# A change to a kernel

A Trainium2 kernel in raw Bass. Each change is traced through the code before it is run; then its result is given, and at the end why.

## The kernel

This version passes the check below. Parts that the changes do not touch are left out, as marked.

~~~python
from contextlib import ExitStack
import concourse.bass as bass
from concourse import mybir
from concourse.alu_op_type import AluOpType as ALU
F32 = mybir.dt.float32
F16 = mybir.dt.float16
BF16 = mybir.dt.bfloat16
U32 = mybir.dt.uint32
I32 = mybir.dt.int32
ACT = mybir.ActivationFunctionType
X_AXIS = mybir.AxisListType.X
RMAX = bass.bass_isa.ReduceOp.absmax
N = 625
D = 512
R = 125
NT = N // R
KC = D // 128
# ... lines 18 to 25 left out
    B = Buffers()
    B.I = I
    def sb(name, shape, dt):
        return ctx.enter_context(nc.sbuf_tensor(name, shape, dt))
    def sem(name):
        return ctx.enter_context(nc.semaphore(name))
    B.x = sb("x", [R, NT, D], F32)
    B.xn_full = sb("xn", [128, NT * D], F32)
    B.xn = B.xn_full[0:R, :].rearrange("p (j d) -> p j d", j=NT)
    B.xnT = sb("xnT", [128, KC * N], F32)
    B.ident = sb("ident", [128, 128], F32)
    B.iota_h = sb("iota_h", [R, N], F16)
    B.iota_f = sb("iota_f", [R, N], F32)
    B.ones = sb("ones", [128, 128], F32)
    B.zero = sb("zero", [128, 512], BF16)
    B.srci = sb("srci", [R, ET], I32)
    B.w = sb("w", [R, ET], F32)
    B.srcf = sb("srcf", [R, ET], F32)
    B.dstf = sb("dstf", [R, ET], F32)
    B.cnt = sb("cnt", [R, NT, N], F32)
    B.wdeg = sb("wdeg", [R, NT], F32)
    B.stats = sb("ln_stats_sb", [R, NT, 6], F32)
    B.mv = sb("ln_mv", [R, NT, 2], F32)
    B.var = sb("ln_var_sb", [R, NT], F32)
    B.root = sb("ln_root", [R, NT], F32)
    B.rstd = sb("ln_rstd_sb", [R, NT], F32)
    B.bank = [ctx.enter_context(nc.psum_tensor(f"bank{i}", [128, 512], F32)) for i in range(8)]
    B.ln_stats, B.ln_aggr, B.ln_rstd, B.ln_norm, B.ln_turn, B.ln_xnT, B.ln_var, B.ln_sqrt = [
        sem(n) for n in ("ln_stats", "ln_aggr", "ln_rstd", "ln_norm", "ln_turn", "ln_xnT", "ln_var", "ln_sqrt")]
    B.ln_calls = 0
    return B
def load_constants(nc, B):
    I = B.I
    with ExitStack() as ctx:
        loaded = ctx.enter_context(nc.semaphore("const_loaded"))
        block = ctx.enter_context(nc.Block())
        @block.sync
        def _(sp):
            sp.dma_start(B.x[:], I["x"].rearrange("(j p) d -> p j d", p=R)).then_inc(loaded, 16)
            sp.dma_start(B.ident[:], I["c_ident"]).then_inc(loaded, 16)
            sp.wait_ge(loaded, 32)
        @block.vector
        def _(dve):
            nc.vector.memset(B.ones[:], 1.0)
            nc.vector.memset(B.zero[:], 0.0)
        @block.gpsimd
        def _(pool):
            nc.gpsimd.iota(B.iota_f[:], [[1, N]], base=0, channel_multiplier=0,
                           allow_small_or_imprecise_dtypes=True)
            nc.gpsimd.iota(B.iota_h[:], [[1, N]], base=0, channel_multiplier=0,
                           allow_small_or_imprecise_dtypes=True)
# ... lines 77 to 107 left out
        def _(pe):
            for j in range(NT):
                pe.wait_ge(B.ln_norm, base + j + 1)
                for c in range(KC):
                    t = nc.tensor.transpose(B.bank[j][:, c * R:(c + 1) * R],
                                            B.xn[:, j, c * 128:(c + 1) * 128], B.ident[0:R, 0:R])
                t.then_inc(B.ln_turn, 1)
        @block.scalar
        def _(act):
            act.wait_ge(B.ln_var, call + 1)
            nc.scalar.activation(B.root[:], B.var[:], ACT.Sqrt).then_inc(B.ln_sqrt, 1)
            for j in range(NT):
                act.wait_ge(B.ln_turn, base + j + 1)
                nc.scalar.copy(B.xnT[:].rearrange("p (c n) -> p c n", c=KC)[:, :, j * R:(j + 1) * R],
                               B.bank[j][:, 0:KC * R].rearrange("p (c n) -> p c n", c=KC)).then_inc(B.ln_xnT, 1)
def count_edges(nc, ctx, B):
    I = B.I
    def sb(name, shape, dt):
        return here.enter_context(nc.sbuf_tensor(name, shape, dt))
    def sem(name):
        return nc.alloc_semaphore(name)
    (loaded, cast, wsplit, hot_ready, hot_used, wcols, done) = [
        sem("cnt_" + n) for n in "loaded cast wsplit hot_ready hot_used wcols done".split()]
    evac = sem("cnt_evac")
    S = N + 3
# ... lines 133 to 139 left out
        block = here.enter_context(nc.Block())
# ... lines 141 to 143 left out
        def _(sp):
            for dst, name in ((B.srci, "src"), (dsti, "dst"), (B.w, "edge_weight")):
                sp.dma_start(dst[:], I[name].rearrange("(p k) -> p k", p=R)).then_inc(loaded, 16)
# ... lines 147 to 195 left out
def chebyshev(nc, ctx, B):
    I = B.I
    K = I["L0_gnn_weight"].shape[0]
    def sb(name, shape, dt):
        return here.enter_context(nc.sbuf_tensor(name, shape, dt))
    def sem(name):
        return nc.alloc_semaphore(name)
# ... lines 203 to 206 left out
    w_loaded = (w_loaded0, w_loaded1)
    xnT = B.xnT[:].rearrange("p (c n) -> p c n", c=KC)
    with ExitStack() as here:
        wk = sb("cheb_w", [128, 2, KC, D], F32)
        bias = sb("cheb_bias", [1, D], F32)
# ... lines 212 to 219 left out
        block = here.enter_context(nc.Block())
        @block.sync
        def _(sp):
            sp.dma_start(bias[:], I["L0_gnn_bias"].rearrange("(a d) -> a d", a=1)).then_inc(bias_loaded, 16)
            for i, k in enumerate(reversed(range(K))):
                if i >= 2:
                    sp.wait_ge(w_used, i - 1)
                sp.dma_start(wk[:, i % 2], I["L0_gnn_weight"][k].rearrange("(c p) n -> p c n", p=128)
                             ).then_inc(w_loaded[i % 2], 16)
# ... lines 229 to 276 left out
        def _(act):
            act.wait_ge(dinv_step, 3)
            nc.scalar.activation(root[:], deg[:], ACT.Sqrt).then_inc(root_done, 1)
# ... lines 280 to 322 left out
def route_expert(nc, ctx, B):
    I = B.I
    EX = I["L0_ffn_Wg"].shape[1]
    def sb(name, shape, dt):
        return here.enter_context(nc.sbuf_tensor(name, shape, dt))
    def sem(name):
        return nc.alloc_semaphore(name)
# ... lines 330 to 333 left out
    xnT = B.xnT[:].rearrange("p (c n) -> p c n", c=KC)
    with ExitStack() as here:
# ... lines 336 to 344 left out
        score = sb("route_score", [1, EX], F32)
        total_e = sb("route_total_e", [1, 1], F32)
        inv = sb("route_inv", [1, 1], F32)
        best = sb("route_best", [1, 8], F32)
        pick = sb("route_pick", [1, 8], U32)
        gate = sb("route_gate", [1, 1], F32)
        gates = sb("route_gates", [R, 1], F32)
        block = here.enter_context(nc.Block())
# ... lines 353 to 386 left out
        def _(act):
            act.wait_ge(top_step, 4)
            nc.scalar.activation(score[:], logit[:], ACT.Exp, bias=neg_top[:], accum_out=total_e[:]
                                 ).then_inc(exp_done, 1)
# ... lines 391 to 413 left out
def gcn(nc, ctx, B):
    I = B.I
    H = I["L1_gnn_W_conv"].shape[1]
    def sb(name, shape, dt):
        return here.enter_context(nc.sbuf_tensor(name, shape, dt))
    def sem(name):
        return nc.alloc_semaphore(name)
    (loaded, deg_step, root_done, rsqrt_step, h_done, h_scaled, h_stored, idx_kept, hot_ready,
     hot_used, agg_done, agg_kept, bias_ready, bias_done, out_done) = [sem("gcn_" + n) for n in (
         "loaded deg_step root_done rsqrt_step h_done h_scaled h_stored idx_kept hot_ready "
         "hot_used agg_done agg_kept bias_ready bias_done out_done").split()]
# ... lines 425 to 427 left out
    xnT = B.xnT[:].rearrange("p (c n) -> p c n", c=KC)
    with ExitStack() as here:
# ... lines 430 to 442 left out
        hot = sb("gcn_hot", [R, 2, N], F32)
        aggT = sb("gcn_aggT", [H, N], F32)
        block = here.enter_context(nc.Block())
        @block.sync
        def _(sp):
            sp.dma_start(wc[:], I["L1_gnn_W_conv"].rearrange("(c p) h -> p c h", p=128)).then_inc(loaded, 16)
            sp.dma_start(wl[:], I["L1_gnn_W_lin"]).then_inc(loaded, 16)
            sp.dma_start(bc[:], I["L1_gnn_b_conv"].rearrange("(h a) -> h a", a=1)).then_inc(loaded, 16)
            sp.dma_start(bl[:], I["L1_gnn_b_lin"].rearrange("(a d) -> a d", a=1)).then_inc(loaded, 16)
            sp.wait_ge(h_scaled, NT)
            sp.dma_start(h_dram.rearrange("(j p) h -> p j h", p=R), h[:]).then_inc(h_stored, 16)
# ... lines 454 to 466 left out
        def _(dve):
# ... lines 468 to 481 left out
            def hots(k, b):
# ... lines 483 to 511 left out
        def _(act):
            act.wait_ge(deg_step, 3)
            nc.scalar.activation(root[:], deg[:], ACT.Sqrt).then_inc(root_done, 1)
# ... lines 515 to 549 left out
def choose_experts(nc, ctx, B):
    I = B.I
# ... lines 552 to 554 left out
    def sb(name, shape, dt):
        return here.enter_context(nc.sbuf_tensor(name, shape, dt))
    def sem(name):
        return nc.alloc_semaphore(name)
    (g_loaded, w_loaded0, w_loaded1, logit_done, step, sum_done, gates_ready, gatesT_done, pick_step, taken_ready,
     taken_done, prod_done, added) = [sem("choose_" + n) for n in (
         "g_loaded w_loaded0 w_loaded1 logit_done step sum_done gates_ready gatesT_done pick_step taken_ready "
         "taken_done prod_done added").split()]
    w_loaded = (w_loaded0, w_loaded1)
    xnT = B.xnT[:].rearrange("p (c n) -> p c n", c=KC)
# ... lines 565 to 579 left out
        block = here.enter_context(nc.Block())
# ... lines 581 to 686 left out
def relational(nc, ctx, B):
    with nc.sbuf_tensor("rel_largest", [128, L2_BASES + 2], F32) as largest:
        B.largest = largest
# ... lines 690 to 695 left out
def relational_rows(nc, ctx, B):
    I = B.I
    NB = I["L2_gnn_bases"].shape[0]
# ... lines 699 to 704 left out
    def sb(name, shape, dt):
        return here.enter_context(nc.sbuf_tensor(name, shape, dt))
    def sem(name):
        return nc.alloc_semaphore(name)
    (comp_loaded, mix_ready, filled, kept_v, kept_a, last_stored, base_looked) = [sem("rel_" + n) for n in (
        "comp_loaded mix_ready filled kept_v kept_a last_stored base_looked").split()]
    w_loaded = [sem(f"rel_w_loaded{b}") for b in range(NB)]
# ... lines 712 to 715 left out
    B.rel_h = nc.dram_tensor("rel_h", (N * NR, D), F32, kind="Internal").ap()
    xnT = B.xnT[:].rearrange("p (c n) -> p c n", c=KC)
# ... lines 718 to 731 left out
        same = sb("rel_same", [128, GROUP], F32)
        mix = sb("rel_mix", [128, GROUP, NR], F32)
        ho = sb("rel_h_sb", [128, 3, Q, D], F32)
        block = here.enter_context(nc.Block())
# ... lines 736 to 887 left out
BUFS = 4
def relational_sum(nc, ctx, B):
    I = B.I
    NR = I["c_w_compT"].shape[1]
    NB = L2_BASES
    def sb(name, shape, dt):
        return here.enter_context(nc.sbuf_tensor(name, shape, dt))
    def sem(name):
        return nc.alloc_semaphore(name)
# ... lines 897 to 902 left out
    with ExitStack() as here:
        et = sb("sum_et", [R, ET], I32)
        norm = sb("sum_norm", [R, ET], F32)
        bias = sb("sum_bias", [1, D], F32)
# ... lines 907 to 911 left out
        hot = sb("sum_hot", [R, BUFS, N], F16)
        mx = sb("sum_mx", [128, 3], F32)
        mxa = sb("sum_mxa", [128, 3], F32)
        bound = sb("sum_bound", [128, 1], F32)
        expo = sb("sum_expo", [128, 1], I32)
        code = sb("sum_code", [128, 2], I32)
        bits = sb("sum_bits", [128, 2], I32)
        scale, inv = bits[0:R, 0:1].bitcast(F32), bits[0:R, 1:2].bitcast(F32)
        block = here.enter_context(nc.Block())
        @block.sync
        def _(sp):
            sp.dma_start(et[:], I["edge_type_32"].rearrange("(p k) -> p k", p=R)).then_inc(loaded, 16)
            sp.dma_start(norm[:], I["edge_weight1"].rearrange("(p k) a -> p (k a)", p=R)).then_inc(loaded, 16)
            sp.dma_start(bias[:], I["L2_gnn_h_bias"].rearrange("(a d) -> a d", a=1)).then_inc(loaded, 16)
# ... lines 926 to 1000 left out
        def _(act):
            act.wait_ge(norm_ready, 1)
            with act.Fori(0, ET // SLOTS) as g:
                for i in range(SLOTS):
# ... lines 1005 to 1010 left out
                    nc.scalar.activation(parts[:, i % BUFS, 0, :], rows[:, i, :], ACT.Copy,
                                         scale=norm[:, bass.ds(k, 1)]).then_inc(hi_ready, 1)
# ... lines 1013 to 1033 left out
CELLS = 4
# ... lines 1035 to 1042 left out
PIECES = 16
# ... lines 1044 to 1049 left out
def lstm(nc, ctx, B):
    with ExitStack() as here:
        def sb(name, shape, dt):
            return here.enter_context(nc.sbuf_tensor("lstm_" + name, shape, dt))
        L = Buffers()
        L.raw = sb("w", [128, BLOCKS + SHIFT, 512], F32)
        L.inv = sb("inv_scale", [128, 1], F32)
# ... lines 1057 to 1063 left out
def lstm_inputs(nc, ctx, B, L):
    I = B.I
    def sb(name, shape, dt):
        return here.enter_context(nc.sbuf_tensor("xg_" + name, shape, dt))
    def sem(name):
        return nc.alloc_semaphore("xg_" + name)
    (b_loaded, w_bias, bias_step, bias_stored, counts_kept, done, hi_ready, rest_ready, mid_ready, lo_ready, lx_done,
     lx_kept, lx_stored, max_step, max_all, scale_step, scale_ready, high_ready, low_ready) = [sem(n) for n in (
         "b_loaded w_bias bias_step bias_stored counts_kept done hi_ready rest_ready mid_ready lo_ready lx_done "
         "lx_kept lx_stored max_step max_all scale_step scale_ready high_ready low_ready").split()]
    w_loaded = [sem(f"w_loaded{i}") for i in range(2)]
    piece_loaded = [sem(f"piece_loaded{i}") for i in range(PIECES)]
    stored = [sem(f"stored{i}") for i in range(4)]
    GROUPS = GATES * 4
    TILES = GROUPS * NT
    PER = BLOCKS // PIECES
    B.xg = nc.dram_tensor("lstm_xg", (GROUPS, STEPS, 3, 512), BF16, kind="Internal").ap()
    B.bias = nc.dram_tensor("lstm_bias", (GROUPS, 3, 512), BF16, kind="Internal").ap()
    B.lx = nc.dram_tensor("lstm_lx", (STEPS, CELLS), F32, kind="Internal").ap()
    B.cnt_kept = nc.dram_tensor("lstm_cnt", (R, NT, N), F32, kind="Internal").ap()
    xnT = B.xnT[:].rearrange("p (c n) -> p c n", c=KC)
# ... lines 1085 to 1090 left out
    split = L.raw[:].bitcast(F16).rearrange("p n (a k) -> p n a k", a=2)
    with ExitStack() as here:
        w = sb("w", [128, 2, KC, 512], F32)
        ws = sb("ws", [128, KC, CELLS], F32)
        bs = sb("bs", [1, CELLS], F32)
        lx = sb("lx_sb", [R, NT, CELLS], F32)
        mx = sb("mx", [128, PIECES], F32)
        mx1 = sb("mx1", [128, 1], F32)
        mxa = sb("mxa", [128, 1], F32)
        expo = sb("expo", [128, 1], I32)
        code = sb("code", [128, 2], I32)
        bits = sb("bits", [128, 2], I32)
        scale = bits[:, 0:1].bitcast(F32)
        block = here.enter_context(nc.Block())
# ... lines 1105 to 1252 left out
def lstm_steps(nc, ctx, B, L):
    I = B.I
    def sb(name, shape, dt):
        return here.enter_context(nc.sbuf_tensor("step_" + name, shape, dt))
    def sem(name):
        return nc.alloc_semaphore("step_" + name)
# ... lines 1259 to 1270 left out
    score = B.bank[4][0:1, 0:8]
    halves = [(c, a) for c in range(KC) for a in range(2)]
    with ExitStack() as here:
# ... lines 1274 to 1280 left out
        pick = sb("pick", [1, 8], U32)
# ... lines 1282 to 1287 left out
        block = here.enter_context(nc.Block())
# ... lines 1289 to 1291 left out
        def _(sp):
            def load(k, slot):
                for a in range(3):
                    sp.dma_start(xg[16 * a:16 * a + 16, bass.ds(slot * XG_CHUNK, XG_CHUNK), :],
                                 B.xg[:, bass.ds(k * XG_CHUNK, XG_CHUNK), a, :]).then_inc(xg_loaded, 16)
# ... lines 1297 to 1312 left out
        def _(pool):
            def keep(t, n):
                pool.wait_ge(h_ready, n)
                nc.gpsimd.tensor_copy(L.h[:, bass.ds(t * 4, 4)], state[:, 4:8]).then_inc(h_kept, 1)
            keep(0, 1)
            with pool.Fori(1, STEPS) as t:
                keep(t, t + 1)
# ... lines 1320 to 1495 left out
        def _(pe):
            for m in range(NT):
                for c in range(KC):
                    last = nc.tensor.transpose(B.bank[m][0:R, c * 128:(c + 1) * 128], h[:, m * R:(m + 1) * R, c],
                                               B.ident[:])
                last.then_inc(turned, 1)
# ... lines 1502 to 1510 left out
HEADS = 4
HID = 256
HH = HEADS * HID
def graph_attention(nc, ctx, B):
    I = B.I
    with ExitStack() as here:
        def sb(name, shape, dt):
            return here.enter_context(nc.sbuf_tensor(name, shape, dt))
# ... lines 1519 to 1525 left out
        xnT = B.xnT[:].rearrange("p (c n) -> p c n", c=KC)
# ... lines 1527 to 1531 left out
def add_self_loops(nc, ctx, B, G):
    loaded, looped = [nc.alloc_semaphore("loops_" + n) for n in ("loaded", "looped")]
    with nc.Block() as block:
        @block.sync
        def _(sp):
            sp.dma_start(G.sel[:], B.I["c_sel4"].rearrange("h (a r) -> h a r", a=HEADS)).then_inc(loaded, 16)
            sp.wait_ge(loaded, 16)
# ... lines 1539 to 1546 left out
def gat_layer(nc, ctx, B, G, layer, inT, kc):
    I = B.I
    def sb(name, shape, dt):
        return here.enter_context(nc.sbuf_tensor(f"gat{layer}_" + name, shape, dt))
    def sem(name):
        return nc.alloc_semaphore(f"gat{layer}_" + name)
    (w_loaded, v_loaded, h_done, h_kept, step, a_ready, aT_done, aT_ready, row_done, e_ready, leaked, masked, top_ready,
     exp_ready, p_ready, p_turned, pT_kept_a, pT_kept_v, out_done, scaled, kept) = [sem(n) for n in (
         "w_loaded v_loaded h_done h_kept step a_ready aT_done aT_ready row_done e_ready leaked masked top_ready "
         "exp_ready p_ready p_turned pT_kept_a pT_kept_v out_done scaled kept").split()]
    with ExitStack() as here:
        w = sb("w", [128, kc, HH], F32)
        att = sb("att", [R, 2, HH], F32)
        bias = sb("bias", [R, HH], F32)
# ... lines 1561 to 1569 left out
        pT = sb("pT", [R, 2, NT, R], F32)
        total = sb("total", [R, 4], F32)
        inv = sb("inv", [R, 4], F32)
        res = sb("res", [R, 2, HID], F32)
        block = here.enter_context(nc.Block())
        TILES = [(hd, m) for hd in range(HEADS) for m in range(NT)]
        M = len(TILES)
# ... lines 1577 to 1587 left out
        def _(pe):
# ... lines 1589 to 1610 left out
            def turn(i):
# ... lines 1612 to 1641 left out
        def _(act):
# ... lines 1643 to 1657 left out
            def expo(i):
                act.wait_ge(top_ready, 2 * i + 2)
                if i >= 2:
                    act.wait_ge(p_turned, i - 1)
                nc.scalar.activation(p[:, i % 2, :], em[:, i % 2, :], ACT.Exp, bias=neg_top[:, i % 2:i % 2 + 1]
                                     ).then_inc(exp_ready, 1)
            def keep_turned(i):
                act.wait_ge(p_turned, i + 1)
                if i >= 2:
                    act.wait_ge(out_done, i - 1)
                nc.scalar.copy(pT[:, i % 2, 0:4, :].rearrange("p t r -> p (t r)"), B.bank[4][0:R, 0:500]
                               ).then_inc(pT_kept_a, 1)
# ... lines 1670 to 1685 left out
        def _(dve):
# ... lines 1687 to 1705 left out
            def row_max(i):
                dve.wait_ge(masked, i + 1)
                if i >= 2:
                    dve.wait_ge(exp_ready, i - 1)
                nc.vector.tensor_reduce(top[:, i % 2:i % 2 + 1], em[:, i % 2, :], X_AXIS, ALU.max).then_inc(top_ready, 1)
# ... lines 1711 to 1713 left out
            def weigh(i):
                hd, m = TILES[i]
                dve.wait_ge(exp_ready, i + 1)
                nc.vector.tensor_tensor_reduce(p[:, i % 2, :], p[:, i % 2, :], B.cnt[:, m, :], 1.0, 0.0, ALU.mult,
                                               ALU.add, total[:, i % 4:i % 4 + 1]).then_inc(p_ready, 1)
            def keep_turned(i):
                dve.wait_ge(p_turned, i + 1)
                if i >= 2:
                    dve.wait_ge(out_done, i - 1)
                nc.vector.tensor_copy(pT[:, i % 2, 4, :], B.bank[5][0:R, 0:R]).then_inc(pT_kept_v, 1)
            def finish(i):
                hd, m = TILES[i]
                s = slice(i % 4, i % 4 + 1)
                dve.wait_ge(p_ready, i + 1)
                nc.vector.tensor_scalar(total[:, s], total[:, s], 1e-16, None, ALU.add).then_inc(step, 1)
                dve.wait_ge(step, 2 * NT + 2 * i + 1)
                nc.vector.reciprocal(inv[:, s], total[:, s]).then_inc(step, 1)
                dve.wait_ge(step, 2 * NT + 2 * i + 2)
                dve.wait_ge(out_done, i + 1)
                if i >= 2:
                    dve.wait_ge(kept, i - 1)
                nc.vector.scalar_tensor_tensor(out=res[:, i % 2, :], in0=B.bank[6 + i % 2][0:R, 0:HID],
                                               scalar=inv[:, s], in1=bias[:, hd * HID:(hd + 1) * HID],
                                               op0=ALU.mult, op1=ALU.add).then_inc(scaled, 1)
            leak(0)
            for i in range(M + 3):
# ... lines 1740 to 1745 left out
                if 2 <= i <= M + 1:
                    keep_turned(i - 2)
# ... lines 1748 to 1750 left out
        def _(pool):
            for i, (hd, m) in enumerate(TILES):
                pool.wait_ge(leaked, i + 1)
                if i >= 2:
                    pool.wait_ge(exp_ready, i - 1)
                nc.gpsimd.tensor_tensor(em[:, i % 2, :], leaky[:, i % 2, :], G.absent[:, m, :], ALU.add
                                        ).then_inc(masked, 1)
def gat_turn(nc, ctx, B, G, layer):
    turned, kept_a, kept_v = [nc.alloc_semaphore(f"gat_turn{layer}_{n}")
                              for n in ("turned", "kept_a", "kept_v")]
    C = HH // 128
    with nc.Block() as block:
        @block.tensor
        def _(pe):
            for c in range(C):
# ... lines 1766 to 1768 left out
                for m in range(NT):
                    b = 2 * (c % 4)
                    o = B.bank[b][:, m * R:(m + 1) * R] if m < 4 else B.bank[b + 1][:, 0:R]
                    last = nc.tensor.transpose(o, G.out[:, m, c * 128:(c + 1) * 128], B.ident[0:R, 0:R])
                last.then_inc(turned, 1)
        @block.scalar
        def _(act):
            for c in range(C):
                act.wait_ge(turned, c + 1)
                nc.scalar.copy(G.outT[:, c, 0:500], B.bank[2 * (c % 4)][:, 0:500]).then_inc(kept_a, 1)
        @block.vector
        def _(dve):
            for c in range(C):
                dve.wait_ge(turned, c + 1)
                nc.vector.tensor_copy(G.outT[:, c, 500:N], B.bank[2 * (c % 4) + 1][:, 0:R]).then_inc(kept_v, 1)
def gat_head(nc, ctx, B, G):
    I = B.I
    loaded, done = [nc.alloc_semaphore("fc_" + n) for n in ("loaded", "done")]
    C = HH // 128
    with ExitStack() as here:
        w = here.enter_context(nc.sbuf_tensor("fc_w", [128, C, D], F32))
        bias = here.enter_context(nc.sbuf_tensor("fc_bias", [1, D], F32))
        block = here.enter_context(nc.Block())
        @block.sync
        def _(sp):
            sp.dma_start(w[:], I["L3_gnn_fcW"].rearrange("(c p) n -> p c n", p=128)).then_inc(loaded, 16)
            sp.dma_start(bias[:], I["L3_gnn_fcb"].rearrange("(a d) -> a d", a=1)).then_inc(loaded, 16)
        @block.tensor
        def _(pe):
            pe.wait_ge(loaded, 32)
            for m in range(NT):
                nc.tensor.matmul(B.bank[m][0:R, :], B.ones[0:1, 0:R], bias[:], start=True, stop=False)
                for c in range(C):
                    last = nc.tensor.matmul(B.bank[m][0:R, :], G.outT[:, c, m * R:(m + 1) * R], w[:, c, :],
                                            start=False, stop=(c == C - 1))
                last.then_inc(done, 1)
        @block.vector
        def _(dve):
            for m in range(NT):
                dve.wait_ge(done, m + 1)
                nc.vector.tensor_tensor(B.x[:, m, :], B.x[:, m, :], B.bank[m][0:R, :], ALU.add)
AH = 8
DK = D // AH
KV = (8, 4, 1)
def routed_attention(nc, ctx, B):
    I = B.I
    NK = len(KV)
    def sb(name, shape, dt):
# ... lines 1817 to 1834 stand in the diff
        r2 = sb("r2", [128, NK], F32)
        rb2 = sb("rb2", [1, NK], F32)
        total = sb("total", [128, KC], F32)
        mean = sb("mean", [128, KC], F32)
        hidden = sb("hidden", [128, 1], F32)
        logit = sb("logit", [1, 8], F32)
        top = sb("top", [1, 8], F32)
        neg_top = sb("neg_top", [1, 1], F32)
# ... lines 1843 to 1864 stand in the diff
            sp.dma_start(r1[:], I["L3_ffn_r_w1"].rearrange("(c p) n -> p c n", p=128)).then_inc(r_loaded, 16)
# ... lines 1866 to 1878 stand in the diff
            nc.vector.tensor_reduce(total[:], xnT, X_AXIS, ALU.add).then_inc(mean_step, 1)
            dve.wait_ge(mean_step, 2)
            nc.vector.tensor_scalar(mean[:], total[:], 1.0 / N, None, ALU.mult).then_inc(mean_step, 1)
            dve.wait_ge(logit_done, 1)
            nc.vector.tensor_copy(logit[:, 0:NK], B.bank[1][0:1, 0:NK]).then_inc(pick_step, 1)
            dve.wait_ge(pick_step, 1)
            nc.vector.max(top[:], logit[:]).then_inc(pick_step, 1)
            dve.wait_ge(pick_step, 2)
            nc.vector.tensor_scalar(neg_top[:], top[:, 0:1], -1.0, None, ALU.mult).then_inc(pick_step, 1)
# ... lines 1888 to 1967 stand in the diff
            nc.scalar.activation(hidden[:], B.bank[0][:, 0:1], ACT.Relu, bias=rb1[:]).then_inc(hidden_ready, 1)
            act.wait_ge(pick_step, 3)
# ... lines 1970 to 2007 stand in the diff
            pe.wait_ge(mean_step, 3)
            for c in range(KC):
                last = nc.tensor.matmul(B.bank[0][:, 0:1], r1[:, c, :], mean[:, c:c + 1], start=(c == 0),
                                        stop=(c == KC - 1))
            last.then_inc(hidden_done, 1)
# ... lines 2013 to 2103 stand in the diff
            if stage is not count_edges:
# ... lines 2105 to 2111 stand in the diff
    out["c_ident"] = np.eye(128, dtype=np.float32)
    out["c_w_compT"] = np.ascontiguousarray(out.pop("L2_gnn_w_comp").T)
    out["c_same16"] = np.tile(np.eye(16, dtype=np.float32), (8, 1))
    out["c_sel4"] = np.kron(np.eye(4, dtype=np.float32), np.ones((1, 125), np.float32))
    order = [1, 2, 0, 3]
    w = out.pop("L2_ffn_W_ih").reshape(4, 4, 4, 4, 32, 4, 128)[:, order]
    out["c_w_ih"] = np.ascontiguousarray(w.transpose(1, 2, 6, 5, 0, 3, 4).reshape(16, 128, 4, 512))
    w = out.pop("L2_ffn_W_hh").reshape(4, 4, 4, 4, 32, 4, 4, 32)[:, order]
    out["c_w_hh"] = np.ascontiguousarray(w.transpose(0, 5, 7, 6, 2, 1, 3, 4).reshape(4, 128, 16, 512))
    for name in ("b_ih", "b_hh"):
        b = out.pop("L2_ffn_" + name).reshape(4, 4, 4, 4, 32)[:, order]
        out["c_" + name] = np.ascontiguousarray(b.transpose(1, 2, 0, 3, 4).reshape(16, 512))
    rows = np.zeros((128, 4, 128), np.float32)
    for n in range(16):
# ... lines 2126 to 2131 stand in the diff
    out["c_w_sel_state"] = np.ascontiguousarray(np.concatenate([c, h], 2))
    out["c_w_sel_x"] = np.ascontiguousarray(w[:, 1024:].reshape(4, 4, 128).transpose(2, 1, 0))
    return out
def kernel(**inputs):
    import numpy as _np
    import concourse.bacc as _bacc
    from concourse import mybir as _mybir
    from concourse.bass_utils import run_bass_kernel_spmd as _run
    nc = _bacc.Bacc("TRN2", target_bir_lowering=False, num_devices=1)
    arrays, aps = {}, {}
    for name, a in lay_out(inputs).items():
        arrays[f"in_{name}"] = a
        aps[name] = nc.dram_tensor(f"in_{name}", a.shape, _mybir.dt.from_np(a.dtype), kind="ExternalInput").ap()
    out = nc.dram_tensor("out_0", (625, 512), _mybir.dt.from_np(_np.dtype("float32")), kind="ExternalOutput").ap()
    program(nc, aps, out)
    r = _run(nc, [arrays], core_ids=[0])
    return r.results[0]["out_0"]
~~~

## The check

Each version is built for the chip and then run in the instruction-level simulator with its race detector on. The run must end, and the outputs must be finite and agree with the reference within bounds. A version can fail by a data race, a semaphore race, a deadlock, NaN or inf, wrong values, a read of memory that it has not written, or a refusal by the build. The simulator fills memory that was never written with NaN and refuses most reads of bytes that still belong to an earlier tile. The race detector takes semaphore waits and drains, with what follows from them, as order. Queue order serves between TensorE's matmuls and transposes, except in the row-tile case below; on another engine it does not order a compute instruction's write after an earlier compute instruction's read, whatever the distance. It also counts as data races, when nothing orders them, two engines on one PSUM bank and 32-partition quadrant, reads included; two matmuls from different row tiles of one tiling mode into one bank and quadrant; and two Pool instructions in which different Q7 cores both read or both write the same 16 partitions, the cores being counted from each operand's start partition. A wait on an engine's compute instruction covers its earlier compute instructions. Most reads of SBUF or PSUM bytes last written under another tensor's name are refused, padding included.

## Change 1, to the kernel above

~~~diff
--- before.py
+++ after.py
@@ -1817,18 +1817,28 @@
         return here.enter_context(nc.sbuf_tensor("att_" + name, shape, dt))
     def sem(name):
         return nc.alloc_semaphore("att_" + name)
-    (r_loaded, mean_step, hidden_done, hidden_ready, logit_done, pick_step, exp_done, hot_ready, hot_wide,
-     hot_kept, w_mixed, added, qk_done, qk_kept, v_done, v_kept, s_done, max_step, max_ready, exp_ready, inv_step,
-     inv_ready, p_ready, p_turned, pT_kept_a, pT_kept_v, o_done, o_kept, out_done) = [sem(n) for n in (
-         "r_loaded mean_step hidden_done hidden_ready logit_done pick_step exp_done hot_ready hot_wide "
-         "hot_kept w_mixed added qk_done qk_kept v_done v_kept s_done max_step max_ready exp_ready inv_step "
-         "inv_ready p_ready p_turned pT_kept_a pT_kept_v o_done o_kept out_done").split()]
-    STAGES = 3
-    w_loaded = [sem(f"w_loaded{i}") for i in range(STAGES)]
+    (r_loaded, mean_step, hidden_done, hidden_ready, logit_done, pick_step, exp_done, picked, wq_loaded, wk_loaded,
+     wv_loaded, wo_loaded, qk_done, qk_kept, qk_tail_kept, v_done, v_kept, s_done, max_step, max_ready, exp_ready,
+     p_turned, pT_kept_a, pT_kept_v, o_done, inv_ready, o_kept, o_turned, oT_kept, out_done, added,
+     out_stored) = [sem(n) for n in (
+         "r_loaded mean_step hidden_done hidden_ready logit_done pick_step exp_done picked wq_loaded wk_loaded "
+         "wv_loaded wo_loaded qk_done qk_kept qk_tail_kept v_done v_kept s_done max_step max_ready exp_ready "
+         "p_turned pT_kept_a pT_kept_v o_done inv_ready o_kept o_turned oT_kept out_done added "
+         "out_stored").split()]
     xnT = B.xnT[:].rearrange("p (c n) -> p c n", c=KC)
-    PAIRS = [(w, i) for w in "qkvo" for i in range(NK)]
-    TILES = [(hd, m) for hd in range(AH) for m in range(NT)]
+    TILES = [(hd, m) for m in range(NT) for hd in range(AH)]
     M = len(TILES)
+    S_SLOTS = 3
+    def score_big(i):
+        return B.bank[i % 3][0:R, 0:500]
+    def score_tail(i):
+        return B.bank[3][0:R, (i % 3) * R:(i % 3 + 1) * R]
+    def turn_big(i):
+        return B.bank[4 + i % 2][0:R, 0:500]
+    def turn_tail(i):
+        return B.bank[3][0:R, 3 * R:4 * R] if i % 2 == 0 else B.bank[6][0:R, 3 * R:4 * R]
+    def sums(i):
+        return B.bank[6][0:R, (i % 3) * (DK + 1):(i % 3 + 1) * (DK + 1)]
     with ExitStack() as here:
         r1 = sb("r1", [128, KC, 128], F32)
         rb1 = sb("rb1", [128, 1], F32)
@@ -1843,22 +1853,20 @@
         score = sb("score", [1, 8], F32)
         best = sb("best", [1, 8], F32)
         pick = sb("pick", [1, 8], U32)
-        pickf = sb("pickf", [1, 1], F32)
-        hot = sb("hot", [1, NK], F32)
-        hots = sb("hots", [128, NK], F32)
-        wstage = sb("wstage", [128, STAGES, KC, D], F32)
-        wmix = sb("wmix", [128, 4, KC, D], F32)
+        wk = sb("wk", [128, KC, D], F32)
+        wq = sb("wq", [128, KC, D], F32)
+        wv = sb("wv", [128, KC, D], F32)
+        wo = sb("wo", [128, KC, D], F32)
         qT = sb("qT", [128, KC, N], F32)
         kT = sb("kT", [128, KC, N], F32)
-        v = sb("v", [R, NT, D], F32)
-        mx = sb("mx", [R, 2, 2], F32)
-        nmx = sb("nmx", [R, 2], F32)
-        p = sb("p", [R, 2, N], F32)
-        s2 = sb("s2", [R, 2, 2], F32)
-        ssum = sb("ssum", [R, 2], F32)
-        inv = sb("inv", [R, 2], F32)
-        pT = sb("pT", [R, 2, NT, N], F32)
-        oT = sb("oT", [128, KC, N], F32)
+        v = sb("v", [R, NT, AH, DK + 1], F32)
+        mx = sb("mx", [R, S_SLOTS, 2], F32)
+        nmx = sb("nmx", [R, S_SLOTS], F32)
+        p = sb("p", [R, S_SLOTS, N], F32)
+        pT = sb("pT", [R, 2, NT, R], F32)
+        inv = sb("inv", [R, 4], F32)
+        o = sb("o", [R, 2, D], F32)
+        oT = sb("oT", [128, 2, KC, R], F32)
         block = here.enter_context(nc.Block())
         @block.sync
         def _(sp):
@@ -1866,13 +1874,19 @@
             sp.dma_start(rb1[:], I["L3_ffn_r_b1"].rearrange("(p a) -> p a", a=1)).then_inc(r_loaded, 16)
             sp.dma_start(r2[:], I["L3_ffn_r_w2"]).then_inc(r_loaded, 16)
             sp.dma_start(rb2[:], I["L3_ffn_r_b2"].rearrange("(a d) -> a d", a=1)).then_inc(r_loaded, 16)
-            for n, (w, i) in enumerate(PAIRS):
-                width = KV[i] * DK if w in "kv" else D
-                if n >= STAGES:
-                    sp.wait_ge(w_mixed, n - STAGES + 1)
-                sp.dma_start(wstage[:, n % STAGES, :, 0:width],
-                             I[f"L3_ffn_w{w}{i}"].rearrange("(c p) n -> p c n", p=128)
-                             ).then_inc(w_loaded[n % STAGES], 16)
+            sp.wait_ge(picked, 1)
+            e = sp.value_load(pick[0:1, 0:1], min_val=0, max_val=NK - 1)
+            def load(name, dst, loaded):
+                sp.dma_start(dst[:], I[name].rearrange("e (c p) n -> p (e c) n", p=128)[:, bass.ds(e * KC, KC), :]
+                             ).then_inc(loaded, 16)
+            load("c_wk", wk, wk_loaded)
+            load("c_wq", wq, wq_loaded)
+            load("c_wv", wv, wv_loaded)
+            load("c_wo", wo, wo_loaded)
+            for m in range(NT):
+                sp.wait_ge(added, m + 1)
+                sp.dma_start(B.out_rows[:, m, :], B.x[:, m, :]).then_inc(out_stored, 16)
+            sp.wait_ge(out_stored, 16 * NT)
         @block.vector
         def _(dve):
             nc.vector.memset(logit[:], -BIG).then_inc(mean_step, 1)
@@ -1888,80 +1902,54 @@
             dve.wait_ge(exp_done, 1)
             nc.vector.max(best[:], score[:]).then_inc(pick_step, 1)
             dve.wait_ge(pick_step, 4)
-            nc.vector.max_index(pick[:], best[:], score[:]).then_inc(pick_step, 1)
-            dve.wait_ge(pick_step, 5)
-            nc.vector.tensor_copy(pickf[:], pick[:, 0:1]).then_inc(pick_step, 1)
-            dve.wait_ge(pick_step, 6)
-            nc.vector.tensor_scalar(hot[:], B.iota_f[0:1, 0:NK], pickf[:], None, ALU.is_equal).then_inc(hot_ready, 1)
-            dve.wait_ge(hot_wide, 1)
-            nc.vector.tensor_copy(hots[:], B.bank[2][:, 0:NK]).then_inc(hot_kept, 1)
-            dve.wait_ge(hot_kept, 1)
-            for n, (w, i) in enumerate(PAIRS):
-                dve.wait_ge(w_loaded[n % STAGES], 16 * (n // STAGES + 1))
-                kv = KV[i] if w in "kv" else AH
-                if i > 0:
-                    dve.wait_ge(w_mixed, n)
-                rep = AH // kv
-                for c in range(KC):
-                    whole = wmix[:, n // NK, c, :].rearrange("p (g r d) -> p g r d", g=kv, r=rep)
-                    heads = wstage[:, n % STAGES, c, 0:kv * DK].rearrange("p (g d) -> p g d", g=kv)
-                    for r in range(rep):
-                        out = whole[:, :, r, :]
-                        if i == 0:
-                            last = nc.vector.tensor_scalar(out, heads, hots[:, 0:1], None, ALU.mult)
-                        else:
-                            last = nc.vector.scalar_tensor_tensor(out=out, in0=heads, scalar=hots[:, i:i + 1],
-                                                                  in1=out, op0=ALU.mult, op1=ALU.add)
-                last.then_inc(w_mixed, 1)
+            nc.vector.max_index(pick[:], best[:], score[:]).then_inc(picked, 1)
+            nc.vector.memset(v[:, :, :, DK:DK + 1], 1.0).then_inc(v_kept, 1)
             for n in range(2 * KC):
                 dve.wait_ge(qk_done, n + 1)
-                dst = (qT, kT)[n // KC]
-                b = 2 * (n % 2)
-                nc.vector.tensor_copy(dst[:, n % KC, 500:N], B.bank[b + 1][:, 0:R]).then_inc(v_kept, 1)
+                dst = (kT, qT)[n // KC]
+                nc.vector.tensor_copy(dst[:, n % KC, 500:N], B.bank[2 * (n % 2) + 1][:, 0:R]).then_inc(qk_tail_kept, 1)
             for m in range(NT):
                 dve.wait_ge(v_done, m + 1)
-                nc.vector.tensor_copy(v[:, m, :], B.bank[4 + m % 4][0:R, :]).then_inc(v_kept, 1)
+                nc.vector.tensor_copy(v[:, m, :, 0:DK], B.bank[4 + m % 4][0:R, :].rearrange("p (h d) -> p h d", h=AH)
+                                      ).then_inc(v_kept, 1)
             def row_max(i):
-                b, s = 2 * (i % 2), slice(i % 2, i % 2 + 1)
+                j = i % S_SLOTS
                 dve.wait_ge(s_done, i + 1)
-                nc.vector.tensor_reduce(mx[:, i % 2, 0:1], B.bank[b][0:R, 0:500], X_AXIS, ALU.max).then_inc(max_step, 1)
-                nc.vector.tensor_reduce(mx[:, i % 2, 1:2], B.bank[b + 1][0:R, 0:R], X_AXIS, ALU.max
-                                        ).then_inc(max_step, 1)
+                nc.vector.tensor_reduce(mx[:, j, 0:1], score_big(i), X_AXIS, ALU.max).then_inc(max_step, 1)
+                nc.vector.tensor_reduce(mx[:, j, 1:2], score_tail(i), X_AXIS, ALU.max).then_inc(max_step, 1)
                 dve.wait_ge(max_step, 2 * i + 2)
-                nc.vector.tensor_scalar(nmx[:, s], mx[:, i % 2, 0:1], mx[:, i % 2, 1:2], -(DK ** -0.5), ALU.max,
+                nc.vector.tensor_scalar(nmx[:, j:j + 1], mx[:, j, 0:1], mx[:, j, 1:2], -(DK ** -0.5), ALU.max,
                                         ALU.mult).then_inc(max_ready, 1)
-            def normalize(i):
-                s = slice(i % 2, i % 2 + 1)
-                dve.wait_ge(exp_ready, i + 1)
-                nc.vector.tensor_tensor(ssum[:, s], s2[:, i % 2, 0:1], s2[:, i % 2, 1:2], ALU.add).then_inc(inv_step, 1)
-                dve.wait_ge(inv_step, 2 * i + 1)
-                nc.vector.reciprocal(inv[:, s], ssum[:, s]).then_inc(inv_step, 1)
-                dve.wait_ge(inv_step, 2 * i + 2)
-                nc.vector.tensor_scalar(p[:, i % 2, :], p[:, i % 2, :], inv[:, s], None, ALU.mult).then_inc(p_ready, 1)
             def keep_turned(i):
+                dve.wait_ge(p_turned, i + 1)
+                if i >= 2:
+                    dve.wait_ge(o_done, i - 1)
+                nc.vector.tensor_copy(pT[:, i % 2, 4, :], turn_tail(i)).then_inc(pT_kept_v, 1)
+            def keep_sums(i):
                 hd, m = TILES[i]
-                dve.wait_ge(p_turned, i + 1)
-                if hd >= 2:
-                    dve.wait_ge(o_done, hd - 1)
-                nc.vector.tensor_copy(pT[:, hd % 2, 4, m * R:(m + 1) * R], B.bank[5][0:R, 0:R]).then_inc(pT_kept_v, 1)
-            def keep_out(hd):
-                dve.wait_ge(o_done, hd + 1)
-                lo = DK * (hd % 2)
-                nc.vector.tensor_copy(oT[lo:lo + DK, hd // 2, 500:N], B.bank[7][lo:lo + DK, 0:R]).then_inc(o_kept, 1)
-            for i in range(M + 2):
-                if i >= 2:
-                    keep_turned(i - 2)
-                    if (i - 2) % NT == 1 and i - 2 > NT:
-                        keep_out((i - 2) // NT - 1)
-                if 1 <= i <= M:
-                    normalize(i - 1)
+                s = slice(i % 4, i % 4 + 1)
+                dve.wait_ge(o_done, i + 1)
+                nc.vector.reciprocal(inv[:, s], sums(i)[:, DK:DK + 1]).then_inc(inv_ready, 1)
+                if m >= 2 and hd == 0:
+                    dve.wait_ge(o_turned, m - 1)
+                dve.wait_ge(inv_ready, i + 1)
+                nc.vector.tensor_scalar(o[:, m % 2, hd * DK:(hd + 1) * DK], sums(i)[:, 0:DK], inv[:, s], None, ALU.mult
+                                        ).then_inc(o_kept, 1)
+            def add_out(m):
+                dve.wait_ge(out_done, m + 1)
+                nc.vector.tensor_tensor(B.x[:, m, :], B.x[:, m, :], B.bank[7][0:R, :], ALU.add).then_inc(added, 1)
+            row_max(0)
+            row_max(1)
+            for i in range(M + 1):
+                if i + 2 < M:
+                    row_max(i + 2)
                 if i < M:
-                    row_max(i)
-            keep_out(AH - 1)
-            for m in range(NT):
-                dve.wait_ge(out_done, m + 1)
-                nc.vector.tensor_tensor(B.x[:, m, :], B.x[:, m, :], B.bank[m % 4][0:R, :], ALU.add
-                                        ).then_inc(added, 1)
+                    keep_turned(i)
+                if i >= 1:
+                    keep_sums(i - 1)
+                if i >= AH and i % AH == 6:
+                    add_out(i // AH - 1)
+            add_out(NT - 1)
         @block.scalar
         def _(act):
             act.wait_ge(hidden_done, 1)
@@ -1970,38 +1958,34 @@
             nc.scalar.activation(score[:], logit[:], ACT.Exp, bias=neg_top[:]).then_inc(exp_done, 1)
             for n in range(2 * KC):
                 act.wait_ge(qk_done, n + 1)
-                dst = (qT, kT)[n // KC]
+                dst = (kT, qT)[n // KC]
                 nc.scalar.copy(dst[:, n % KC, 0:500], B.bank[2 * (n % 2)][:, 0:500]).then_inc(qk_kept, 1)
             def expo(i):
-                b = 2 * (i % 2)
+                j = i % S_SLOTS
                 act.wait_ge(max_ready, i + 1)
-                if i >= 2:
-                    act.wait_ge(p_turned, i - 1)
-                    act.wait_ge(inv_step, 2 * (i - 2) + 1)
-                nc.scalar.activation(p[:, i % 2, 0:500], B.bank[b][0:R, 0:500], ACT.Exp, bias=nmx[:, i % 2:i % 2 + 1],
-                                     scale=DK ** -0.5, accum_out=s2[:, i % 2, 0:1])
-                nc.scalar.activation(p[:, i % 2, 500:N], B.bank[b + 1][0:R, 0:R], ACT.Exp,
-                                     bias=nmx[:, i % 2:i % 2 + 1], scale=DK ** -0.5, accum_out=s2[:, i % 2, 1:2]
+                if i >= S_SLOTS:
+                    act.wait_ge(p_turned, i - S_SLOTS + 1)
+                nc.scalar.activation(p[:, j, 0:500], score_big(i), ACT.Exp, bias=nmx[:, j:j + 1], scale=DK ** -0.5)
+                nc.scalar.activation(p[:, j, 500:N], score_tail(i), ACT.Exp, bias=nmx[:, j:j + 1], scale=DK ** -0.5
                                      ).then_inc(exp_ready, 1)
             def keep_turned(i):
-                hd, m = TILES[i]
                 act.wait_ge(p_turned, i + 1)
-                if hd >= 2:
-                    act.wait_ge(o_done, hd - 1)
-                nc.scalar.copy(pT[:, hd % 2, 0:4, m * R:(m + 1) * R],
-                               B.bank[4][0:R, 0:500].rearrange("p (t r) -> p t r", t=4)).then_inc(pT_kept_a, 1)
-            def keep_out(hd):
-                act.wait_ge(o_done, hd + 1)
-                lo = DK * (hd % 2)
-                nc.scalar.copy(oT[lo:lo + DK, hd // 2, 0:500], B.bank[6][lo:lo + DK, 0:500]).then_inc(o_kept, 1)
-            for i in range(M + 2):
                 if i >= 2:
-                    keep_turned(i - 2)
-                    if (i - 2) % NT == 1 and i - 2 > NT:
-                        keep_out((i - 2) // NT - 1)
-                if i < M:
-                    expo(i)
-            keep_out(AH - 1)
+                    act.wait_ge(o_done, i - 1)
+                nc.scalar.copy(pT[:, i % 2, 0:4, :].rearrange("p t r -> p (t r)"), turn_big(i)).then_inc(pT_kept_a, 1)
+            def keep_oT(m):
+                act.wait_ge(o_turned, m + 1)
+                if m >= 2:
+                    act.wait_ge(out_done, m - 1)
+                nc.scalar.copy(oT[:, m % 2].rearrange("p c r -> p (c r)"), B.bank[7][:, 0:500]).then_inc(oT_kept, 1)
+            expo(0)
+            for i in range(M):
+                if i + 1 < M:
+                    expo(i + 1)
+                keep_turned(i)
+                if i >= AH and i % AH == 2:
+                    keep_oT(i // AH - 1)
+            keep_oT(NT - 1)
         @block.tensor
         def _(pe):
             pe.wait_ge(r_loaded, 64)
@@ -2013,91 +1997,95 @@
             pe.wait_ge(hidden_ready, 1)
             nc.tensor.matmul(B.bank[1][0:1, 0:NK], B.ones[0:1, 0:1], rb2[:], start=True, stop=False)
             nc.tensor.matmul(B.bank[1][0:1, 0:NK], hidden[:], r2[:], start=False, stop=True).then_inc(logit_done, 1)
-            pe.wait_ge(hot_ready, 1)
-            nc.tensor.matmul(B.bank[2][:, 0:NK], B.ones[0:1, :], hot[:], start=True, stop=True).then_inc(hot_wide, 1)
-            pe.wait_ge(hot_kept, 1)
+            pe.wait_ge(wk_loaded, 16)
             for n in range(2 * KC):
-                which, c2 = n // KC, n % KC
-                pe.wait_ge(w_mixed, NK * (which + 1))
+                c2 = n % KC
+                if n == KC:
+                    pe.wait_ge(wq_loaded, 16)
                 if n >= 2:
                     pe.wait_ge(qk_kept, n - 1)
-                    pe.wait_ge(v_kept, n - 1)
+                    pe.wait_ge(qk_tail_kept, n - 1)
                 b = 2 * (n % 2)
                 for c in range(KC):
-                    wt = wmix[:, which, c, c2 * 128:(c2 + 1) * 128]
+                    wt = (wk, wq)[n // KC][:, c, c2 * 128:(c2 + 1) * 128]
                     nc.tensor.matmul(B.bank[b][:, 0:500], wt, xnT[:, c, 0:500], start=(c == 0), stop=(c == KC - 1))
                     last = nc.tensor.matmul(B.bank[b + 1][:, 0:R], wt, xnT[:, c, 500:N], start=(c == 0),
                                             stop=(c == KC - 1))
                 last.then_inc(qk_done, 1)
-            pe.wait_ge(w_mixed, 3 * NK)
+            pe.wait_ge(wv_loaded, 16)
             for m in range(NT):
                 if m >= 4:
-                    pe.wait_ge(v_kept, 2 * KC + m - 3)
+                    pe.wait_ge(v_kept, m - 2)
                 for c in range(KC):
-                    last = nc.tensor.matmul(B.bank[4 + m % 4][0:R, :], xnT[:, c, m * R:(m + 1) * R], wmix[:, 2, c, :],
+                    last = nc.tensor.matmul(B.bank[4 + m % 4][0:R, :], xnT[:, c, m * R:(m + 1) * R], wv[:, c, :],
                                             start=(c == 0), stop=(c == KC - 1))
                 last.then_inc(v_done, 1)
             pe.wait_ge(qk_kept, 2 * KC)
-            pe.wait_ge(v_kept, 2 * KC + NT)
+            pe.wait_ge(qk_tail_kept, 2 * KC)
             def scores(i):
                 hd, m = TILES[i]
-                lo, b = DK * (hd % 2), 2 * (i % 2)
-                if i >= 2:
-                    pe.wait_ge(exp_ready, i - 1)
+                lo = DK * (hd % 2)
+                if i >= S_SLOTS:
+                    pe.wait_ge(exp_ready, i - S_SLOTS + 1)
                 q = qT[lo:lo + DK, hd // 2, m * R:(m + 1) * R]
-                nc.tensor.matmul(B.bank[b][0:R, 0:500], q, kT[lo:lo + DK, hd // 2, 0:500], start=True, stop=True)
-                nc.tensor.matmul(B.bank[b + 1][0:R, 0:R], q, kT[lo:lo + DK, hd // 2, 500:N], start=True, stop=True
+                nc.tensor.matmul(score_big(i), q, kT[lo:lo + DK, hd // 2, 0:500], start=True, stop=True)
+                nc.tensor.matmul(score_tail(i), q, kT[lo:lo + DK, hd // 2, 500:N], start=True, stop=True
                                  ).then_inc(s_done, 1)
             def turn(i):
-                pe.wait_ge(p_ready, i + 1)
-                if i >= 1:
-                    pe.wait_ge(pT_kept_a, i)
-                    pe.wait_ge(pT_kept_v, i)
+                pe.wait_ge(exp_ready, i + 1)
+                if i >= 2:
+                    pe.wait_ge(pT_kept_a, i - 1)
+                    pe.wait_ge(pT_kept_v, i - 1)
                 for t in range(NT):
-                    o = B.bank[4][0:R, t * R:(t + 1) * R] if t < 4 else B.bank[5][0:R, 0:R]
-                    last = nc.tensor.transpose(o, p[:, i % 2, t * R:(t + 1) * R], B.ident[0:R, 0:R])
+                    dst = turn_big(i)[:, t * R:(t + 1) * R] if t < 4 else turn_tail(i)
+                    last = nc.tensor.transpose(dst, p[:, i % S_SLOTS, t * R:(t + 1) * R], B.ident[0:R, 0:R])
                 last.then_inc(p_turned, 1)
-            def sum_head(hd):
-                lo = DK * (hd % 2)
-                pe.wait_ge(pT_kept_a, NT * (hd + 1))
-                pe.wait_ge(pT_kept_v, NT * (hd + 1))
-                if hd >= 1:
-                    pe.wait_ge(o_kept, 2 * hd)
+            def sum_values(i):
+                hd, m = TILES[i]
+                pe.wait_ge(pT_kept_a, i + 1)
+                pe.wait_ge(pT_kept_v, i + 1)
+                if i >= 3:
+                    pe.wait_ge(o_kept, i - 2)
                 for t in range(NT):
-                    vt = v[:, t, hd * DK:(hd + 1) * DK]
-                    nc.tensor.matmul(B.bank[6][lo:lo + DK, 0:500], vt, pT[:, hd % 2, t, 0:500], start=(t == 0),
-                                     stop=(t == NT - 1))
-                    last = nc.tensor.matmul(B.bank[7][lo:lo + DK, 0:R], vt, pT[:, hd % 2, t, 500:N],
-                                            start=(t == 0), stop=(t == NT - 1))
+                    last = nc.tensor.matmul(sums(i), pT[:, i % 2, t, :], v[:, t, hd, :], start=(t == 0),
+                                            stop=(t == NT - 1))
                 last.then_inc(o_done, 1)
+            def turn_out(m):
+                pe.wait_ge(o_kept, AH * (m + 1))
+                if m >= 1:
+                    pe.wait_ge(added, m)
+                for c in range(KC):
+                    last = nc.tensor.transpose(B.bank[7][:, c * R:(c + 1) * R], o[:, m % 2, c * 128:(c + 1) * 128],
+                                               B.ident[0:R, 0:R])
+                last.then_inc(o_turned, 1)
+            def project(m):
+                pe.wait_ge(oT_kept, m + 1)
+                for c in range(KC):
+                    last = nc.tensor.matmul(B.bank[7][0:R, :], oT[:, m % 2, c, :], wo[:, c, :], start=(c == 0),
+                                            stop=(c == KC - 1))
+                last.then_inc(out_done, 1)
             scores(0)
             scores(1)
-            for i in range(M):
-                turn(i)
-                if i + 2 < M:
-                    scores(i + 2)
-                if i % NT == 0 and i > 0:
-                    sum_head(i // NT - 1)
-            sum_head(AH - 1)
-            pe.wait_ge(o_kept, 2 * AH)
-            pe.wait_ge(w_mixed, 4 * NK)
-            for m in range(NT):
-                if m >= 4:
-                    pe.wait_ge(added, m - 3)
-                for c in range(KC):
-                    last = nc.tensor.matmul(B.bank[m % 4][0:R, :], oT[:, c, m * R:(m + 1) * R], wmix[:, 3, c, :],
-                                            start=(c == 0), stop=(c == KC - 1))
-                last.then_inc(out_done, 1)
-def store(nc, ctx, B, out):
-    stored = nc.alloc_semaphore("out_stored")
-    with nc.Block() as block:
-        @block.sync
-        def _(sp):
-            sp.dma_start(out.rearrange("(j p) d -> p j d", p=R), B.x[:]).then_inc(stored, 16)
-            sp.wait_ge(stored, 16)
+            pe.wait_ge(v_kept, NT + 1)
+            scores(2)
+            pe.wait_ge(wo_loaded, 16)
+            for i in range(M + 1):
+                if i < M:
+                    turn(i)
+                if i + S_SLOTS < M:
+                    scores(i + S_SLOTS)
+                if i >= 1:
+                    sum_values(i - 1)
+                if i >= AH and i % AH == 2:
+                    turn_out(i // AH - 1)
+                if i >= AH and i % AH == 4:
+                    project(i // AH - 1)
+            turn_out(NT - 1)
+            project(NT - 1)
 def program(nc, I, out):
     with ExitStack() as ctx:
         B = allocate(nc, ctx, I)
+        B.out_rows = out.rearrange("(j p) d -> p j d", p=R)
         load_constants(nc, B)
         for stage in (count_edges, chebyshev, route_expert, gcn, choose_experts, relational, lstm, graph_attention,
                       routed_attention):
@@ -2105,7 +2093,6 @@
                 layernorm(nc, B)
             with nc.cleanup_on_exit():
                 stage(nc, ctx, B)
-        store(nc, ctx, B, out)
 def lay_out(inputs):
     import numpy as np
     out = {k: np.ascontiguousarray(v) for k, v in inputs.items()}
@@ -2126,6 +2113,9 @@
         rows[n:48:16, n // 4, 32 * (n % 4)] = 1.0
         rows[64 + 3 * n:64 + 3 * n + 3, n // 4, 32 * (n % 4)] = 1.0
     out["c_xg_rows"] = rows
+    for name in "qkvo":
+        ws = [out.pop(f"L3_ffn_w{name}{i}") for i in range(3)]
+        out["c_w" + name] = np.stack([np.repeat(w.reshape(512, -1, 64), 512 // w.shape[1], 1).reshape(512, 512) for w in ws])
     w = out.pop("L2_ffn_W_sel")
     h, c = (w[:, i * 512:(i + 1) * 512].reshape(4, 4, 4, 32).transpose(1, 3, 0, 2).reshape(128, 4, 4)
             for i in range(2))
~~~

### Trace

1. The diff, in order.
 - Names: the semaphore list is replaced. TILES becomes row-block major (m outer, hd inner), M = 40. Helpers: score_big(i) is bank i%3, score_tail(i) is bank 3 cols (i%3)·125, turn_big is bank 4+i%2, turn_tail is bank 3 cols 375:500 (even i) or bank 6 cols 375:500 (odd i), and sums is bank 6 cols (i%3)·65.
 - Buffers: wstage and wmix go; wk, wq, wv, wo come. v is [125,5,8,65]; p has 3 slots; o and oT have 2 slots each.
 - sync: waits `picked`, loads the chosen expert by register, later stores x rows.
 - vector, scalar, tensor: new pipeline. store() goes. lay_out stacks and head-repeats the weights.

2. Weights. KV = (8,4,1) gives k/v widths 512, 256, 64. `reshape(512,-1,64)` with `np.repeat(..., 512 // w.shape[1], 1)` gives reps 1, 2, 8, so head g·rep+r takes group g, as the old `whole[:, :, r, :]` did. q and o get rep 1. For w_o, columns are repeated once, so it is unchanged. The stack is [3,512,512]; `"e (c p) n -> p (e c) n"`: the stride of c is 128·512 and of e is 512·512 = 4·(128·512), so (e c) merges. `bass.ds(e*KC, KC)` reaches 12 rows at most. Closed.

3. Pick. `max_index(pick...)` increments picked, SP waits 1, then value_load from SBUF. score[3:8] holds exp(-BIG...) = 0, so the index lies in 0..2. `pick` is U32. Legal on the printed lines; whether the register load needs more is not shown.

4. QK phase. kT first: (kT,qT)[n//4] with wk for n<4. PE waits qk_kept and qk_tail_kept ≥ n-1 for n≥2, on banks 0/1 and 2/3. Banks 0 and 1 at n=0: bank 0 was read by ACT (hidden) and bank 1 by DVE (logit copy). PE waits wk_loaded, which follows picked, which follows both. n=1 uses banks 2,3 and is fresh within this stage. Closed.
 - Does `wk` wait cover the DMA's data? One DMA per semaphore, full 16. Closed.

5. V phase. DVE: the memset of the ones column gives v_kept=1, then each copy adds one. PE at m=4 waits v_kept ≥ 2: memset plus m=0's copy, so bank 4 is read. Same-semaphore increments are all by DVE, in order. v copy: out [125,8,64] from PSUM [125,(8 64)]. Final v_kept is 6; PE waits NT+1 = 6 before scores(2). Closed.

6. Does scores(0) start safely? Bank 0 and bank 3 cols 0:125: PE waited qk_kept 8 and qk_tail_kept 8. scores(1): bank 1, bank 3 cols 125:250. Now the bank question: bank 3 holds three score tails and an even turn tail. The check counts two engines on one bank and quadrant as a race. scores(1) writes bank 3 while DVE row_max(0) may read score_tail(0) in bank 3. What orders PE's scores(1) write against DVE's read in row_max(0)?
 - DVE waits `s_done` ≥ 1, incremented by scores(0)'s second matmul. PE goes on to scores(1) at once: no wait (i<3). So DVE reads bank 3 cols 0:125, quadrants 0-3, while PE may write bank 3 cols 125:250. Nothing orders them.
 - row_max(0) first reads bank 0 (500 columns), then score_tail(0). scores(1) writes bank 1 (500 columns) then bank 3. PE waits none, DVE waits only s_done 1. By order relations, unordered.

7. Does a wait happen to close it? PE's next waits are v_kept 6 (before scores(2)), wo_loaded, exp_ready. v_kept ≥ 6 covers earlier DVE work only. row_max(0) comes after v_kept 6 in DVE order. scores(1) is issued before that wait. So scores(1) may finish before DVE's row_max(0), but DVE waits s_done ≥ 1 only and no wait makes DVE see scores(1). Unordered both ways.

8. The later case. scores(2) waits v_kept 6, which precedes row_max(0) on DVE. scores(2) writes bank 3 cols 250:375 while DVE reads score_tail(0), score_tail(1) and ACT expo(0) reads score_tail(0). Unordered too.
 - Middle trip i=10: scores(13) waits exp_ready ≥ 11, so expo(10) has finished. ACT may be in expo(11), reading bank 3 cols 250:375, while PE writes bank 3 cols 125:250. No wait stands between.
 - ACT against DVE: expo(i+1) reads bank 3 as row_max(i+2) reads bank 3, both after max_ready i+2; reads count among two engines as well.
 - Real overlap in time at this point is nearly sure: row_max(i+2) and expo(i+1) both run on ready data.

9. Is the bank rule about the same quadrant? All rows 0:125 span the four quadrants. The Trainium skill's PSUM page states that every pairing of two different engines on one bank and 32-partition quadrant collides, disjoint columns and reads against reads included. So disjoint columns give no shelter.

10. Compare the version before: it had b = 2·(i%2) for scores, tails in bank b+1, each pair of banks freed by exp_ready; turn tail in bank 5. row_max(i) came before expo(i) through max_ready. No score or turn bank held two tiles' live data. The sharing of bank 3 is new.

11. Bank 6 likewise: sums(i) in cols 0:195 and the odd turn tail in 375:500. turn(i+1), odd, writes bank 6 while DVE keep_sums(i-1) reads sums(i-1). At i=2: PE order is turn(2), scores(5), sum_values(1), then turn(3) writing bank 6, waiting exp_ready 4 and pT_kept 2. DVE keep_sums(1) waits o_done 2 and reads bank 6. Unordered again.
 - start=True within bank 6: sum_values(i) starts and ends a group with only PE's own transposes outside it; it clears bits for finished groups only. Values hold. In bank 3 each score is a single matmul, start=True. Values hold.

12. Other places. Bank 7: V of m=3 was read before v_kept 6. turn_out(m) writes it after added m; keep_oT reads; project waits oT_kept m+1; add_out waits out_done. Closed. At i=40, PE has no turn; sum_values(39), turn_out(4) waits o_kept 40. DVE keep_sums(39) runs at i=40. At DVE i=14, add_out(0) comes after keep_sums(13); PE project(0) at i=12 waits oT_kept 1, ACT keep_oT(0) at i=10 waits o_turned 1 from PE i=10, which waits o_kept 8, keep_sums(7) at DVE i=8. No cycle. PE turn_out(1) at i=18 waits added 1, DVE i=14. Fine.
 - inv_ready: DVE read-after-write is waited. o slot reuse waits o_turned m-1 at m≥2. p slot: expo(i) waits p_turned i-2, so slot i-3 is turned. nmx slot j: row_max(i) writes nmx[j] after s_done i+1, which needs exp_ready i-2, that is expo(i-3) done. Closed. pT: o_done i-1. Closed.
 - `out_stored` gathers five DMAs and waits only for the total 80. Closed.

13. Weighing. Deadlock: none found; values and space appear sound, as the new buffers (4 weights at 8 KiB) replace 24 + 32 KiB of staging and mixing. Earliest expected fault: the first tiles put PE writes, ACT reads and DVE reads in bank 3 with no order among them, and between engines the detector takes only waits and drains, with what follows from them, as order. The forecast is a data race through PSUM bank sharing, present on every schedule.

Verdict before the run: it fails with a data race (chance of passing: 4 in 100).

### Result

The version failed with a data race.

~~~text
PsumBankConflict: PSUM bank conflict (core 0): PE WRITE(bank3) and the earlier PE WRITE(bank3) both use PSUM bank 3, partitions 0-31, and nothing orders them: the earlier instruction is PE instruction #101269 and engine PE is only synchronized with PE instructions through #101251. PSUM collision: two Tensor Engine matmuls from different row tiles (stationary operands at SBUF partitions 0 and 64, tiling mode 64x128) write the same PSUM bank quadrant (partitions 0-124 and 0-124) without ordering. The PE array runs different row tiles of one tiling mode concurrently; on trn2 this is NRT error 1004 (PSUM_COLLISION) at 4 or more fp32 columns per matmul and silently wrong sums at 1-2 columns.
Prior Instruction I-12099 :  PE Matmult out=[dt.float32@bank3_set:[[512, 125], [1, 125]]] in=[dt.float32@att_kT_set+500:[[2500, 64], [1, 125]], dt.float32@att_qT_set:[[2500, 64], [1, 125]]] start_tensor_calc=True stop_tensor_calc=True tile_size=(64, 128) tile_position=(0, 0)  update:S[att_s_done]++1
Current Instruction I-12101 :  PE Matmult out=[dt.float32@bank3_set+125:[[512, 125], [1, 125]]] in=[dt.float32@att_kT_set+160500:[[2500, 64], [1, 125]], dt.float32@att_qT_set+160000:[[2500, 64], [1, 125]]] start_tensor_calc=True stop_tensor_calc=True tile_size=(64, 128) tile_position=(64, 0)  update:S[att_s_done]++1
~~~

## Trying a fix

The message pairs two TensorE tail writes. I-12099 (#101269) is scores(0), hd 0, row tile 0, bank 3 from column 0; I-12101 is scores(1), hd 1, row tile 64, bank 3 from column 125. PE is synchronized only through #101251, since neither call has a slot wait. The new score_tail put every tail in bank 3. Queue order does not serve across row tiles of one tiling mode in one bank and quadrant, and the readers race there too, as steps 6 to 8 found. Bank 6 mixes sums with odd turn tails, and turn_tail also uses bank 3. A repair needs each bank to hold one live product. A 625-column score or turn takes two banks, so eight banks allow two score slots, one turn slot, one sums bank and bank 7. Turn and sums reuse must then wait for the immediately preceding evacuation.

~~~diff
--- before.py
+++ after.py
@@ -1829,13 +1829,13 @@
     TILES = [(hd, m) for m in range(NT) for hd in range(AH)]
     M = len(TILES)
-    S_SLOTS = 3
+    S_SLOTS = 2
     def score_big(i):
-        return B.bank[i % 3][0:R, 0:500]
+        return B.bank[2 * (i % 2)][0:R, 0:500]
     def score_tail(i):
-        return B.bank[3][0:R, (i % 3) * R:(i % 3 + 1) * R]
+        return B.bank[2 * (i % 2) + 1][0:R, 0:R]
     def turn_big(i):
-        return B.bank[4 + i % 2][0:R, 0:500]
+        return B.bank[4][0:R, 0:500]
     def turn_tail(i):
-        return B.bank[3][0:R, 3 * R:4 * R] if i % 2 == 0 else B.bank[6][0:R, 3 * R:4 * R]
+        return B.bank[5][0:R, 0:R]
     def sums(i):
         return B.bank[6][0:R, (i % 3) * (DK + 1):(i % 3 + 1) * (DK + 1)]
@@ -2034,7 +2034,7 @@
             def turn(i):
                 pe.wait_ge(exp_ready, i + 1)
-                if i >= 2:
-                    pe.wait_ge(pT_kept_a, i - 1)
-                    pe.wait_ge(pT_kept_v, i - 1)
+                if i >= 1:
+                    pe.wait_ge(pT_kept_a, i)
+                    pe.wait_ge(pT_kept_v, i)
                 for t in range(NT):
                     dst = turn_big(i)[:, t * R:(t + 1) * R] if t < 4 else turn_tail(i)
@@ -2045,6 +2045,6 @@
                 pe.wait_ge(pT_kept_a, i + 1)
                 pe.wait_ge(pT_kept_v, i + 1)
-                if i >= 3:
-                    pe.wait_ge(o_kept, i - 2)
+                if i >= 1:
+                    pe.wait_ge(o_kept, i)
                 for t in range(NT):
                     last = nc.tensor.matmul(sums(i), pT[:, i % 2, t, :], v[:, t, hd, :], start=(t == 0),
@@ -2068,5 +2068,4 @@
             scores(1)
             pe.wait_ge(v_kept, NT + 1)
-            scores(2)
             pe.wait_ge(wo_loaded, 16)
             for i in range(M + 1):
~~~

Even heads use banks 0 and 1, odd heads banks 2 and 3, so a score bank sees one row tile, and exp_ready i-1 covers both readers before reuse. Turn banks 4 and 5 wait for copy i; bank 6 waits for o_kept i. The new risk is a cycle: sum_values(k) at PE trip k+1 needs keep_sums(k-1) at DVE trip k, whose inputs come from PE trip k, so none appears. The stores remain untested and could hide a second fault. Chance of passing: 83 in 100.

The patched version passed the check.

The run confirms the patch under the check; the patched version was not run on a chip. It cures the fault: each score bank now serves one row tile, and the turn and sums banks are refilled only after their readers. It gives up the third score and `p` slot, the second turn slot, and the overlap of `sum_values(i)` with `keep_sums(i-1)`. Only the PSUM slots had to shrink, not `p`. The rule also asks for less than the one live product per bank named before the patch: accesses that waits put in order may share a bank. No hunk was tested alone.

## Why change 1 failed

The deciding rule stands in the check and the message: queue order does not serve between TensorE writes from different row tiles of one tiling mode in one bank and quadrant. Before the change, the row tile changed only with the head, every five tiles. `scores(i)` and `scores(i+1)` used separate bank pairs, and `scores(i)` waited for `exp_ready` ≥ i-1 before it reused a pair.

The Trainium skill's PSUM page reports error 1004 for such pairs at 4 or more fp32 columns per matmul. Here the 500-column matmul of `scores(1)` stands between the two tail writes, and whether they overlap on a chip was not run. The same bank was also open to unordered ScalarE and VectorE reads beside TensorE writes, which that page says collide when they overlap.

The trace in hindsight. The shared bank was found, but not the pair reported. Step 6 settled on bank 3 and saw that `scores(1)` has no wait, yet paired its write with the read in `row_max(0)`. Step 13 named "PE writes, ACT reads and DVE reads in bank 3" as the earliest expected fault; the conflict that the run reported first has no read in it. Step 9 weighed only pairings of two different engines, and no step applied the row-tile rule to `lo`.

The cross-engine hazards of steps 6 to 8 on bank 3 and step 11 on bank 6 follow from the printed waits but were not reached by the failing run. The patched version has neither: scores use separate bank pairs, and bank 6 holds only `sums`, guarded by `o_kept` ≥ i.

To carry over. When PSUM slots are packed into one bank, check TensorE writes against each other as well as against readers. Work out each matmul's row tile from its operands' start partition, and require a wait or an explicit drain wherever different row tiles of one tiling mode meet in one bank and quadrant.
